# Re-staging of the attention phase: the final-layernorm split and gate logits move one step later, the output projection moves to the head of the next step, and loads and per-engine step order are rearranged

A Trainium2 kernel in raw Bass, reviewed for correctness before it was run.

## The reference

~~~python
import numpy as np
import jax
import jax.numpy as jnp
def _softmax(x, axis=-1):
    return jax.nn.softmax(x, axis=axis)
def _gelu(x):
    return jax.nn.gelu(x, approximate=True)
def _silu(x):
    return jax.nn.silu(x)
def _sigmoid(x):
    return jax.nn.sigmoid(x)
def _layernorm(x, axis=-1, eps=1e-05):
    m = jnp.mean(x, axis=axis, keepdims=True)
    v = jnp.var(x, axis=axis, keepdims=True)
    return (x - m) / jnp.sqrt(v + eps)
def _scatter_add(tgt, idx, src, axis=0):
    return tgt.at[idx].add(src)
def _segment_sum(src, seg, n):
    return jax.ops.segment_sum(src, seg, n)
kernel_name = 'mk_xattn_ffn_d1_seqx_r4_36979a'
def setup_inputs(seed: int=0):
    np.random.seed(seed)
    _w = jnp.asarray
    def _rec_inputs():
        import jax
        import jax.numpy as jnp
        _rk = jax.random.key(seed)
        x = -0.0003929 + 0.9999 * jax.random.normal(jax.random.fold_in(_rk, 1), (8, 256, 256), jnp.float32)
        _lenS = 256 - jax.random.randint(jax.random.fold_in(_rk, 7), (8,), 0, max(1, 256 // 4) + 1, jnp.int32)
        _lenS2 = 256 - jax.random.randint(jax.random.fold_in(_rk, 8), (8,), 0, max(1, 256 // 4) + 1, jnp.int32)
        _ctx_1024P = jax.random.normal(jax.random.fold_in(_rk, 11), (8, 16, 256), jnp.float32)
        _ctx_1024c = jax.random.dirichlet(jax.random.fold_in(_rk, 511), 0.3 * jnp.ones((16,), jnp.float32), (8, 256))
        _ctx_1024t = jnp.einsum('bsk,bkd->bsd', _ctx_1024c, _ctx_1024P)
        _ctx_1024t = _ctx_1024t * jax.lax.rsqrt(jnp.mean(jnp.square(_ctx_1024t)) + 1e-12) * 0.953939
        ctx_1024 = 2.81802e-05 + 1.00001 * (_ctx_1024t + 0.3 * jax.random.normal(jax.random.fold_in(_rk, 611), (8, 256, 256), jnp.float32))
        _validS = jnp.arange(256)[None, :] < _lenS[:, None]
        _validS2 = jnp.arange(256)[None, :] < _lenS2[:, None]
        _causal = jnp.tril(jnp.ones((256, 256), dtype=bool))
        mask_BxSxS2_ff1 = jnp.where(jnp.ones((8, 256, 256), dtype=bool), 1.0, 0.0).astype(jnp.float32)
        mask_BxS2_ff1 = jnp.where(jnp.ones((8, 256), dtype=bool), 1.0, 0.0).astype(jnp.float32)
        return (x, ctx_1024, mask_BxSxS2_ff1, mask_BxS2_ff1)
    x, ctx_1024, mask_BxSxS2_ff1, mask_BxS2_ff1 = _rec_inputs()
    def _L0_xattn_setup():
        import jax, jax.numpy as jnp
        import numpy as np
        key = jax.random.key(seed)
        ks = jax.random.split(key, 5)
        B, S, D = (8, 512, 256)
        return {'query': jax.random.normal(ks[0], (B, S, D), dtype=jnp.float32), 'key': jax.random.normal(ks[1], (B, S, D), dtype=jnp.float32), 'value': jax.random.normal(ks[2], (B, S, D), dtype=jnp.float32), 'cell_mask': jnp.ones((B, S, S), dtype=jnp.float32), 'seq_mask': jnp.ones((B, S), dtype=jnp.float32), 'W_k': jax.random.normal(ks[3], (D, D), dtype=jnp.float32) * (1.0 / np.sqrt(D)), 'b_k': jnp.zeros((D,), dtype=jnp.float32), 'W_o': jax.random.normal(ks[4], (D, D), dtype=jnp.float32) * (1.0 / np.sqrt(D)), 'b_o': jnp.zeros((D,), dtype=jnp.float32)}
    _L0_xattn_all = _L0_xattn_setup()
    _L0_xattn_in = {k: v for k, v in _L0_xattn_all.items() if k in ('W_k', 'b_k', 'W_o', 'b_o')}
    del _L0_xattn_all
    def _L0_ffn_setup():
        import jax, jax.numpy as jnp
        import numpy as np
        EPS = 1e-05
        LN_EPS = 1e-05
        NUM_EXPERTS = 8
        TOP_K = 2
        HIDDEN = 256
        INTER = 512
        def _swiglu(x, wg, wu, wd):
            return jax.nn.silu(x @ wg) * (x @ wu) @ wd
        key = jax.random.key(seed)
        ks = jax.random.split(key, 10)
        B, S, H, I, E = (8, 1024, HIDDEN, INTER, NUM_EXPERTS)
        std_h = 1.0 / np.sqrt(H)
        std_i = 1.0 / np.sqrt(I)
        return {'x': jax.random.normal(ks[0], (B, S, H), dtype=jnp.float32), 'ln_scale': jnp.ones((H,), dtype=jnp.float32), 'ln_bias': jnp.zeros((H,), dtype=jnp.float32), 'gate_w': jax.random.normal(ks[1], (E, H), dtype=jnp.float32) * 0.01, 'Wg': jax.random.normal(ks[2], (E, H, I), dtype=jnp.float32) * std_h, 'Wu': jax.random.normal(ks[3], (E, H, I), dtype=jnp.float32) * std_h, 'Wd': jax.random.normal(ks[4], (E, I, H), dtype=jnp.float32) * std_i, 'sWg': jax.random.normal(ks[5], (H, I), dtype=jnp.float32) * std_h, 'sWu': jax.random.normal(ks[6], (H, I), dtype=jnp.float32) * std_h, 'sWd': jax.random.normal(ks[7], (I, H), dtype=jnp.float32) * std_i}
    _L0_ffn_all = _L0_ffn_setup()
    _L0_ffn_in = {k: v for k, v in _L0_ffn_all.items() if k in ('ln_scale', 'ln_bias', 'gate_w', 'Wg', 'Wu', 'Wd', 'sWg', 'sWu', 'sWd')}
    del _L0_ffn_all
    return {'x': x, 'ctx_1024': ctx_1024, 'mask_BxSxS2_ff1': mask_BxSxS2_ff1, 'mask_BxS2_ff1': mask_BxS2_ff1, 'L0_xattn_W_k': _L0_xattn_in['W_k'], 'L0_xattn_b_k': _L0_xattn_in['b_k'], 'L0_xattn_W_o': _L0_xattn_in['W_o'], 'L0_xattn_b_o': _L0_xattn_in['b_o'], 'L0_ffn_ln_scale': _L0_ffn_in['ln_scale'], 'L0_ffn_ln_bias': _L0_ffn_in['ln_bias'], 'L0_ffn_gate_w': _L0_ffn_in['gate_w'], 'L0_ffn_Wg': _L0_ffn_in['Wg'], 'L0_ffn_Wu': _L0_ffn_in['Wu'], 'L0_ffn_Wd': _L0_ffn_in['Wd'], 'L0_ffn_sWg': _L0_ffn_in['sWg'], 'L0_ffn_sWu': _L0_ffn_in['sWu'], 'L0_ffn_sWd': _L0_ffn_in['sWd']}
def reference(x, ctx_1024, mask_BxSxS2_ff1, mask_BxS2_ff1, L0_xattn_W_k, L0_xattn_b_k, L0_xattn_W_o, L0_xattn_b_o, L0_ffn_ln_scale, L0_ffn_ln_bias, L0_ffn_gate_w, L0_ffn_Wg, L0_ffn_Wu, L0_ffn_Wd, L0_ffn_sWg, L0_ffn_sWu, L0_ffn_sWd):
    import jax
    import jax.numpy as jnp
    def _L0_xattn_ref(query, key, value, cell_mask, seq_mask, W_k, b_k, W_o, b_o):
        import jax, jax.numpy as jnp
        import numpy as np
        k_proj = jnp.einsum('bkd,qd->bkq', key, W_k) + b_k
        scores = jnp.einsum('bqd,bkd->bqk', query, k_proj)
        scores = scores + jnp.log(cell_mask) + jnp.log(seq_mask)[:, None, :]
        p_attn = jax.nn.softmax(scores, axis=-1)
        x = jnp.einsum('bqk,bkd->bqd', p_attn, value)
        return jnp.einsum('bqd,od->bqo', x, W_o) + b_o
    def _L0_ffn_ref(x, ln_scale, ln_bias, gate_w, Wg, Wu, Wd, sWg, sWu, sWd):
        import jax, jax.numpy as jnp
        import numpy as np
        EPS = 1e-05
        LN_EPS = 1e-05
        NUM_EXPERTS = 8
        TOP_K = 2
        HIDDEN = 256
        INTER = 512
        def _swiglu(x, wg, wu, wd):
            return jax.nn.silu(x @ wg) * (x @ wu) @ wd
        B, S, H = x.shape
        xf = x.reshape(-1, H)
        mu = jnp.mean(xf, axis=-1, keepdims=True)
        var = jnp.var(xf, axis=-1, keepdims=True)
        xn = (xf - mu) * jax.lax.rsqrt(var + LN_EPS) * ln_scale + ln_bias
        logits = xn @ gate_w.T
        probs = jax.nn.softmax(logits, axis=-1)
        tk_probs, tk_idx = jax.lax.top_k(probs, TOP_K)
        tk_probs = tk_probs / (jnp.sum(tk_probs, axis=-1, keepdims=True) + EPS)
        onehot = tk_idx[..., None] == jnp.arange(NUM_EXPERTS)[None, None, :]
        w = jnp.sum(tk_probs[..., None] * onehot.astype(tk_probs.dtype), axis=1)
        out = _swiglu(xf, sWg, sWu, sWd)
        for e in range(NUM_EXPERTS):
            out = out + w[:, e:e + 1] * _swiglu(xf, Wg[e], Wu[e], Wd[e])
        return out.reshape(B, S, H)
    x = x + _L0_xattn_ref(_layernorm(x, axis=-1), ctx_1024, ctx_1024, mask_BxSxS2_ff1, mask_BxS2_ff1, L0_xattn_W_k, L0_xattn_b_k, L0_xattn_W_o, L0_xattn_b_o)
    x = x + _L0_ffn_ref(_layernorm(x, axis=-1), L0_ffn_ln_scale, L0_ffn_ln_bias, L0_ffn_gate_w, L0_ffn_Wg, L0_ffn_Wu, L0_ffn_Wd, L0_ffn_sWg, L0_ffn_sWu, L0_ffn_sWd)
    return x
_drawn_inputs = setup_inputs
def setup_inputs(seed=0):
    import zlib
    import numpy as np
    out = dict(_drawn_inputs(seed))
    spreads = {'L0_xattn_b_k': (0.0, 0.1),
     'L0_xattn_b_o': (0.0, 0.1),
     'L0_ffn_ln_scale': (1.0, 0.2),
     'L0_ffn_ln_bias': (0.0, 0.1)}
    factors = {}
    for name, (base, spread) in spreads.items():
        noise = np.random.default_rng([zlib.crc32(name.encode()), seed]).standard_normal(out[name].shape)
        drawn = base * np.exp(spread * noise) if base else spread * noise
        out[name] = jnp.asarray(drawn.astype(out[name].dtype))
    for name, factor in factors.items():
        out[name] = (out[name] * factor).astype(out[name].dtype)
    return out
~~~

## The kernel before

This version passed the check below.

Parts that the change does not touch are left out, as marked.

~~~python
from contextlib import ExitStack
import concourse.bass as bass
from concourse import mybir
from concourse.alu_op_type import AluOpType as ALU
ACT = mybir.ActivationFunctionType
AX = mybir.AxisListType
F32 = mybir.dt.float32
F16 = mybir.dt.float16
BF16 = mybir.dt.bfloat16
I32 = mybir.dt.int32
U32 = mybir.dt.uint32
P = 128
B, S, D = 8, 256, 256
QT = S // P
DC = D // P
T = B * QT
N = B * S
E, TOP_K = 8, 2
I = 512
IC = I // P
CH = D * I // P
ET = N * TOP_K // P + E - 1
ROW = D + 2
LN_EPS = 1e-5
EPS = 1e-5
TINY = 2.0 ** -64
MASKED = -1e30
SX, SW, SG, SH = 2.0 ** 8, 2.0 ** 6, 2.0 ** 8, 4.0
CHUNKS_A = 8
FIRST_CHUNKS = 3
def at_least(eng, sem, count):
    if not (isinstance(count, int) and count <= 0):
        eng.wait_ge(sem, count)
def alone(eng, passed):
    eng.sem_inc(passed, 1)
def xattn_moe_kernel(nc, x, ctx_kd, ctx_dk, cell_mask, seq_mask, wk_t, wo_t, b_o, cols, experts, dispatch, out):
    with ExitStack() as stack:
        def sb(name, shape, dt=F32):
            return stack.enter_context(nc.sbuf_tensor(name, shape, dt))
        def sem(name):
            return stack.enter_context(nc.semaphore(name))
        bank = [stack.enter_context(nc.psum_tensor(f"bank{i}", [P, 512], F32)) for i in range(8)]
# ... lines 43 to 65 left out
        slot = [work[:, i * 512:(i + 1) * 512] for i in range(15)]
        def two(ap):
            return ap.rearrange("p (t d) -> p t d", t=2)
        x_in = [two(slot[0]), two(slot[1])]
# ... lines 70 to 136 left out
        tp_done, pt_ready, a_done, at_ready, o_done = (
            sem("tp_done"), sem("pt_ready"), sem("a_done"), sem("at_ready"), sem("o_done"))
        rinv_ready, x1_ready = sem("rinv_ready"), sem("x1_ready")
        stats_ready, mv_ready, ve_ready, ln_ready, r0_ready, nt_ready = (
            sem("stats_ready"), sem("mv_ready"), sem("ve_ready"), sem("ln_ready"), sem("r0_ready"), sem("nt_ready"))
        dve_passed, pool_passed = sem("dve_passed"), sem("pool_passed")
        row_ready, mvx_ready = sem("row_ready"), sem("mvx_ready")
        xf_ready, st3_ready, mv3_ready, txf_done, xhi_ready, xlo_ready, lg_done = (
            sem("xf_ready"), sem("st3_ready"), sem("mv3_ready"), sem("txf_done"), sem("xhi_ready"),
            sem("xlo_ready"), sem("lg_done"))
        whi_ready, wlo_ready = sem("whi_ready"), sem("wlo_ready")
        route = sem("route")
# ... lines 149 to 162 left out
        def ix(ap, i):
            return ap[bass.ds(i, 1)].rearrange("o p t d -> (o p) t d") if len(ap.shape) == 4 else \
                ap[bass.ds(i, 1)].rearrange("o p d -> (o p) d")
        block = stack.enter_context(nc.Block())
        @block.sync
        def _(sp):
            def load_x(b, q):
                at_least(sp, xln_ready, b - 1)
                at_least(sp, xb_ready, b - 1)
                sp.dma_start(x_in[q], ix(x_v, b)).then_inc(x_loaded[q], 16)
            def load_ctx(b, q):
                at_least(sp, k_done, b - 1)
                sp.dma_start(c_dk[q], ix(dk_v, b)).then_inc(dk_loaded[q], 16)
                at_least(sp, a_done, b - 1)
                sp.dma_start(c_kd[q], ix(kd_v, b)).then_inc(kd_loaded[q], 16)
            def load_mask(b, q):
                at_least(sp, logm_ready, b - 1)
                sp.dma_start(cm[q], ix(cm_v, b)).then_inc(cm_loaded[q], 16)
            def load_seq(b):
                at_least(sp, seqm_ready, b)
                sp.dma_start(sm[:, :], seq_mask[bass.ds(b, 1), :].to_broadcast([P, S])).then_inc(sm_loaded, 16)
            def load_chunk(c, q):
                at_least(sp, wlo_ready, c - 1)
                sp.dma_start(stage[q][:, :], experts[bass.ds(c, 1)].rearrange("o p d -> (o p) d")
                             ).then_inc(w_loaded[q], 16)
            load_x(0, 0)
            sp.dma_start(wk[:, :, :], wk_t.rearrange("(c p) q -> p c q", p=P)).then_inc(consts_in, 16)
            sp.dma_start(col[:, :, :], cols).then_inc(consts_in, 16)
            sp.dma_start(bo[:, :], b_o.to_broadcast([P, D])).then_inc(consts_in, 16)
            load_ctx(0, 0)
            load_mask(0, 0)
            load_seq(0)
            load_x(1, 1)
            sp.dma_start(wo[:, :, :], wo_t.rearrange("(c p) o -> p c o", p=P)).then_inc(consts_in, 16)
            load_chunk(0, 0)
            load_chunk(1, 1)
            load_ctx(1, 1)
            load_mask(1, 1)
            load_chunk(2, 0)
            sp.wait_ge(consts_made, 3)
            third = ET // 3
            for i in range(3):
                sp.dma_start(disp_v[i * third:(i + 1) * third].rearrange("i p r -> p i r"),
                             pad_row.rearrange("p (o r) -> p o r", o=1).to_broadcast([P, third, ROW])
                             ).then_inc(pads_written, 16)
            sp.dma_start(out_v[T], rows[:, T - 1, 0:D]).then_inc(pads_written, 16)
            def loads(b, q):
                load_x(b + 2, q)
                if not isinstance(b, int) or b >= 1:
                    load_ctx(b + 1, 1 - q)
                    load_mask(b + 1, 1 - q)
                    load_seq(b + 1)
                    load_chunk(b + FIRST_CHUNKS - 1, q)
            loads(0, 0)
            load_seq(1)
            loads(1, 1)
            with sp.Fori(0, (B - 2 - 2) // 2) as turn:
                b = sp.snap(turn * 2 + 2)
                loads(b, 0)
                loads(b + 1, 1)
            for b in (B - 2, B - 1, B):
                if b + 1 < B:
                    load_ctx(b + 1, (b + 1) % 2)
                    load_mask(b + 1, (b + 1) % 2)
                    load_seq(b + 1)
                load_chunk(b + FIRST_CHUNKS - 1, b % 2)
            def store_shared(s, q):
                sp.wait_ge(y_ready, s + 1)
                sp.dma_start(ix(out_v, s), y[q]).then_inc(shared_stored[q], 16)
            c0 = FIRST_CHUNKS + CHUNKS_A
            for s in range(2):
                load_chunk(c0 + s, (c0 + s) % 2)
            load_chunk(c0 + 2, c0 % 2)
            store_shared(0, 0)
            with sp.Fori(0, (T - 3 - 1) // 2) as turn:
                s = sp.snap(turn * 2 + 1)
                load_chunk(s + c0 + 2, (c0 + 1) % 2)
                store_shared(s, 1)
                load_chunk(s + c0 + 3, c0 % 2)
                store_shared(s + 1, 0)
            load_chunk(T - 3 + c0 + 2, (c0 + 1) % 2)
            def load_rows(i, q):
                at_least(sp, h_ready, i + T - 3)
# ... lines 246 to 254 left out
            load_rows(3, 3)
            with sp.Fori(0, (ET - 3 - 4) // 4) as turn:
                i = sp.snap(turn * 4 + 4)
                for q in range(4):
                    load_rows(i + q, q)
# ... lines 260 to 262 left out
        def _(pool):
# ... lines 264 to 267 left out
            pool.iota(rows[:, T - 1, D + 1:D + 2].bitcast(I32), pattern=[[1, 1]], base=N, channel_multiplier=1
                      ).then_inc(consts_made, 1)
            pool.memset(ident[:, :], 0.0).then_inc(tri_zero, 1)
            pool.wait_ge(tri_zero, 2)
            pool.affine_select(out=ident[:, :], in_=ident[:, :], compare_op=ALU.not_equal, fill=1.0, base=0,
                               pattern=[[-1, P]], channel_multiplier=1).then_inc(consts_made, 1)
            def residual(b, q):
                pool.wait_ge(x_loaded[q], 8 * (b - q) + 16)
                pool.tensor_tensor(x1[:, bass.ds(b * QT, QT), :], x_in[q],
                                   bo[:, :].rearrange("p (o d) -> p o d", o=1).to_broadcast([P, QT, D]), ALU.add
                                   ).then_inc(xb_ready, 1)
            def keep_row(c):
                pool.wait_ge(xf_ready, c + 1)
                pool.tensor_copy(rows[:, bass.ds(c * QT, QT), 0:D], xf).then_inc(row_ready, 1)
            def masks(b, q):
                pool.wait_ge(logm_made, b + 1)
# ... lines 284 to 302 left out
            pool.iota(desc[:, :, :], pattern=[[-1, E], [0, T]], base=E, channel_multiplier=0,
                      allow_small_or_imprecise_dtypes=True).then_inc(consts_made, 1)
            pool.iota(tile_no[:, :, :], pattern=[[1, ET], [0, E]], base=0, channel_multiplier=0,
                      allow_small_or_imprecise_dtypes=True).then_inc(consts_made, 1)
            residual(2, 0)
            masks(1, 1)
# ... lines 309 to 329 left out
            for k in range(TOP_K):
                pool.wait_ge(w_ready, k + 1)
                for t in range(T):
                    pool.indirect_dma_start(dispatch, bass.IndirectOffsetOnAxis(pos[k][:, t:t + 1], 0),
                                            rows[:, t, :], None).then_inc(rows_sent[k], 16)
            for i in range(2):
                pool.wait_ge(shared_stored[i], 16 * T // 2)
# ... lines 337 to 351 left out
        def _(act):
            act.preload_act_table_set("natural_log_exp_and_others")
            def split_hi(c, q):
                act.wait_ge(w_loaded[q], 8 * (c - q) + 16)
                act.activation(w_hi[:, bass.ds(c * CH, CH)], stage[q][:, :], ACT.Copy, scale=SW
                               ).then_inc(whi_ready, 1)
            def rough_rstd(n, a, z_):
                act.wait_ge(ve_ready, n)
                act.activation(r0[:, a:z_], ve[:, a:z_], ACT.Ln).then_inc(ln_ready, 1)
# ... lines 361 to 368 left out
            def k_out(b):
                act.wait_ge(k_done, b + 1)
                for m in range(DC):
                    e = act.activation(k_t[:, m, :], two(bank[1][:, :])[:, m, :], ACT.Identity, bias=col[:, m, 2:3])
                e.then_inc(kt_ready, 1)
            def x_out(b):
                act.wait_ge(tx_done, b + 1)
                act.activation(x_t, two(bank[0][:, :]), ACT.Copy).then_inc(xt_ready, 1)
            def p_out(c):
                act.wait_ge(tp_done, c + 1)
                act.activation(p_t, two(bank[3][:, :]), ACT.Copy).then_inc(pt_ready, 1)
            def a_out(c):
                act.wait_ge(a_done, c + 1)
                act.activation(a_t, two(bank[4][:, :]), ACT.Copy).then_inc(at_ready, 1)
            def xf_hi(c):
                act.wait_ge(txf_done, c + 1)
                act.activation(xt_hi[:, bass.ds(c * QT, QT), :, :],
                               bank[6][:, :].rearrange("p (t c q) -> p t c q", t=QT, c=DC), ACT.Copy, scale=SX
                               ).then_inc(xhi_ready, 1)
            def logs(b, q):
                act.wait_ge(cm_loaded[q], 8 * (b - q) + 16)
                at_least(act, s_masked, b)
                act.activation(log_m[:, :, :], cm[q], ACT.Ln, bias=tiny[:, :])
                at_least(act, logm_ready, b)
                act.wait_ge(sm_loaded, 16 * b + 16)
                act.activation(sm_log[:, :], sm[:, :], ACT.Ln, bias=tiny[:, :]).then_inc(logm_made, 1)
            act.wait_ge(consts_made, 3)
            rough_rstd(1, 2, 4)
            split_hi(0, 0)
            def step(b, q, first=False, last=False, chunk=True):
                s1 = not isinstance(b, int) or b < B
                s2 = not isinstance(b, int) or 1 <= b <= B
                s3 = not isinstance(b, int) or 2 <= b
                if s2:
                    exps(b - 1, 1 - q)
                if s1:
                    k_out(b)
                if s2:
                    p_out(b - 1)
                if s1:
                    x_out(b)
                if s2:
                    a_out(b - 1)
                if s3 or (isinstance(b, int) and b + 1 < B):
                    rough_rstd(b + 2, 0 if s3 else 2, 4 if (not isinstance(b, int) or b + 1 < B) else 2)
                if s1:
                    logs(b, q)
                if s3:
                    xf_hi(b - 2)
                if not isinstance(b, int) or 1 <= b <= CHUNKS_A:
                    split_hi(b + FIRST_CHUNKS - 1, q)
            step(0, 0)
            split_hi(1, 1)
            split_hi(2, 0)
            step(1, 1)
            with act.Fori(0, (B - 2 - 2) // 2) as turn:
                b = act.snap(turn * 2 + 2)
                step(b, 0)
                step(b + 1, 1)
            for b in range(B - 2, B + 2):
                step(b, b % 2)
            act.wait_ge(ve3_ready, 1)
            act.activation(r03, ve3, ACT.Ln).then_inc(ln_ready, 1)
            act.wait_ge(ln_ready, B + 4)
            act.activation(r03, r03, ACT.Exp, scale=-0.5).then_inc(r03_ready, 1)
            act.wait_ge(d_ready, 1)
            act.activation(expo, tmp, ACT.Exp).then_inc(expo_ready, 1)
            act.preload_act_table(ACT.Silu)
            def silu(n, q):
# ... lines 438 to 444 left out
            def xe_out(i, q):
                act.wait_ge(tg_done, i + 1)
                act.activation(xe_hi[q], bank[6][:, 0:D].rearrange("p (c t) -> p c t", c=DC), ACT.Copy, scale=SX
                               ).then_inc(ghi_ready, 1)
            def y_out(n, r):
                act.wait_ge(d_done, n + 1)
                at_least(act, added, 16 * (n - T - 3))
                act.activation(y[r], bank[5][:, 0:D], ACT.Copy, scale=1.0 / (SH * SW)
                               ).then_inc(y_ready, 1)
            c0 = FIRST_CHUNKS + CHUNKS_A
            silu(0, 0)
            split_hi(c0, c0 % 2)
            def shared(s, q):
                h_out(s - 1)
                silu(s, q)
                split_hi(s + c0, (c0 + q) % 2)
            shared(1, 1)
            shared(2, 0)
# ... lines 463 to 469 left out
            split_hi(T - 1 + c0, (c0 + T - 1) % 2)
            def expert(i, k, more=True, y_too=True):
                h_out(i + T - 1)
                if more:
                    xe_out(i + 1, (k + 1) % 2)
                silu(i + T, k % 2)
                if y_too:
                    y_out(i + T - 1, (k + 3) % 4)
            expert(0, 0, y_too=False)
            act.wait_ge(shared_stored[0], 16 * T // 2)
            act.wait_ge(shared_stored[1], 16 * T // 2)
            for i in range(1, 5):
                expert(i, i % 4)
            with act.Fori(0, (ET - 2 - 5) // 4) as turn:
                i = act.snap(turn * 4 + 5)
                for k in range(4):
                    expert(i + k, (1 + k) % 4)
            expert(ET - 2, (ET - 2) % 4)
            expert(ET - 1, (ET - 1) % 4, more=False)
            h_out(ET + T - 1)
            y_out(ET + T - 1, (ET - 1) % 4)
        @block.vector
        def _(dve):
            def split_lo(c, q):
                dve.wait_ge(whi_ready, c + 1)
                dve.scalar_tensor_tensor(w_lo[:, bass.ds(c * CH, CH)], stage[q][:, :], SW,
                                         w_hi[:, bass.ds(c * CH, CH)], ALU.mult, ALU.subtract
                                         ).then_inc(wlo_ready, 1)
            def seq_penalty(b):
                dve.wait_ge(logm_made, b + 1)
                dve.tensor_scalar(sm[:, :], sm[:, :], 0.0, MASKED, ALU.is_le, ALU.mult).then_inc(smp_ready, 1)
                dve.wait_ge(smp_ready, b + 1)
                dve.tensor_tensor(sm_log[:, :], sm_log[:, :], sm[:, :], ALU.add).then_inc(seqm_ready, 1)
            def add_mask_and_max(c):
                dve.wait_ge(s_done, c + 1)
                dve.wait_ge(logm_ready, c + 1)
                at_least(dve, tp_done, c)
                dve.tensor_tensor(p, two(bank[2][:, :]), log_m[:, :, :], ALU.add).then_inc(s_masked, 1)
                dve.wait_ge(s_masked, c + 1)
                dve.tensor_reduce(nmax[:, :], p, AX.X, ALU.max, negate=True).then_inc(max_ready, 1)
            def norms(n, c, q1, b, q):
                a, z_ = (0 if c is not None else 2), (4 if b is not None else 2)
                if c is not None:
                    dve.wait_ge(p_ready, c + 1)
                    dve.reciprocal(rinv[:, :], sums[q1][:, :]).then_inc(rinv_ready, 1)
                    dve.wait_ge(rinv_ready, c + 1)
                    dve.wait_ge(o_done, c + 1)
                    dve.wait_ge(xb_ready, c + 1)
                    for t in range(QT):
                        i = dve.scalar_tensor_tensor(x1[:, bass.ds(c * QT + t, 1), :].rearrange("p o d -> p (o d)"),
                                                     two(bank[5][:, :])[:, t, :], rinv[:, t:t + 1],
                                                     x1[:, bass.ds(c * QT + t, 1), :].rearrange("p o d -> p (o d)"),
                                                     ALU.mult, ALU.add)
                    i.then_inc(x1_ready, 1)
                if b is not None:
                    dve.wait_ge(x_loaded[q], 8 * (b - q) + 16)
                    alone(dve, dve_passed)
                    for t in range(QT):
                        i = dve.bn_stats(stats[:, 2 + t, :], x_in[q][:, t, :])
                if c is not None:
                    dve.wait_ge(x1_ready, c + 1)
                    alone(dve, dve_passed)
                    for t in range(QT):
                        i = dve.bn_stats(stats[:, t, :], x1[:, bass.ds(c * QT + t, 1), :].rearrange("p o d -> p (o d)"))
                i.then_inc(stats_ready, 1)
                dve.wait_ge(stats_ready, n)
                alone(dve, dve_passed)
                for s in range(a, z_):
                    i = dve.bn_aggr(mv[:, s, :], stats[:, s, :])
                i.then_inc(mv_ready, 1)
                dve.wait_ge(mv_ready, n)
                v = ve[:, a:z_]
                dve.tensor_scalar(v, mv[:, a:z_, 1], LN_EPS, None, ALU.add).then_inc(ve_ready, 1)
                dve.wait_ge(r0_ready, n)
                r = r0[:, a:z_]
                newton(r, v, r2[:, a:z_], rstd[:, a:z_], nt_ready, 3 * (n - 1))
                if c is not None:
                    dve.wait_ge(row_ready, c + 1)
                    for t in range(QT):
                        i = dve.tensor_scalar(xf[:, t, :],
                                              x1[:, bass.ds(c * QT + t, 1), :].rearrange("p o d -> p (o d)"),
                                              mv[:, t, 0:1], rstd[:, t:t + 1], ALU.subtract, ALU.mult)
                    i.then_inc(xf_ready, 1)
                if b is not None:
                    at_least(dve, tx_done, b)
                    for t in range(QT):
                        i = dve.tensor_scalar(xln[:, t, :], x_in[q][:, t, :], mv[:, 2 + t, 0:1],
                                              rstd[:, 2 + t:3 + t], ALU.subtract, ALU.mult)
                    i.then_inc(xln_ready, 1)
            def newton(r, v, t2, res, chain, base):
                dve.tensor_tensor(t2, r, r, ALU.mult).then_inc(chain, 1)
                dve.wait_ge(chain, base + 1)
                dve.scalar_tensor_tensor(t2, t2, -0.5, v, ALU.mult, ALU.mult).then_inc(chain, 1)
                dve.wait_ge(chain, base + 2)
                dve.scalar_tensor_tensor(res, t2, 1.5, r, ALU.add, ALU.mult).then_inc(chain, 1)
                dve.wait_ge(chain, base + 3)
            def xf_stats_and_lo(c):
                dve.wait_ge(xf_ready, c + 1)
                alone(dve, dve_passed)
                for t in range(QT):
                    i = dve.bn_stats(stats3[:, t, :], xf[:, t, :])
                i.then_inc(st3_ready, 1)
                dve.wait_ge(st3_ready, c + 1)
                alone(dve, dve_passed)
                for t in range(QT):
                    i = dve.bn_aggr(mv_xf[:, t, :], stats3[:, t, :])
                i.then_inc(mvx_ready, 1)
                dve.wait_ge(mvx_ready, c + 1)
                dve.tensor_copy(mv3[:, bass.ds(c * QT, QT), :], mv_xf[:, :, :]).then_inc(mv3_ready, 1)
                dve.wait_ge(xhi_ready, c + 1)
                dve.scalar_tensor_tensor(xt_lo[:, bass.ds(c * QT, QT), :, :].rearrange("p t c q -> p (t c q)"),
                                         bank[6][:, :], SX,
                                         xt_hi[:, bass.ds(c * QT, QT), :, :].rearrange("p t c q -> p (t c q)"),
                                         ALU.mult, ALU.subtract).then_inc(xlo_ready, 1)
            norms(1, None, None, 0, 0)
            dve.wait_ge(consts_in, 64)
            for c in range(DC):
                dve.tensor_scalar(gate_bias[:, c, 0:E], col[:, c, 3:3 + E], col[:, c, 0:1], None, ALU.mult)
                i = dve.tensor_scalar(gate_bias[:, c, E:2 * E], col[:, c, 3:3 + E], col[:, c, 1:2], None, ALU.mult)
            i.then_inc(gates_made, 1)
            dve.wait_ge(gates_made, 1)
            dve.tensor_scalar(gate_hi[:, :, :], gate_bias[:, :, 0:E], SG, None, ALU.mult).then_inc(gates_made, 1)
            dve.wait_ge(gates_made, 2)
            dve.scalar_tensor_tensor(gate_lo[:, :, :], gate_bias[:, :, 0:E], SG, gate_hi[:, :, :],
                                     ALU.mult, ALU.subtract).then_inc(gates_made, 1)
            dve.wait_ge(gb_summed, 1)
            dve.tensor_copy(sg_c[:, :, :], bank[7][:, P:P + 2 * E].rearrange("p (a e) -> p a e", a=2)
                            ).then_inc(gb_copied, 1)
            split_lo(0, 0)
            def step(b, q):
                s2 = not isinstance(b, int) or 1 <= b <= B
                s3 = not isinstance(b, int) or 2 <= b
                nxt = not isinstance(b, int) or b + 1 < B
                if s2:
                    add_mask_and_max(b - 1)
                if s3 or nxt:
                    norms(b + 2, b - 2 if s3 else None, q, b + 1 if nxt else None, 1 - q)
                if not isinstance(b, int) or b < B:
                    seq_penalty(b)
                if s3:
                    xf_stats_and_lo(b - 2)
                if not isinstance(b, int) or 1 <= b <= CHUNKS_A:
                    split_lo(b + FIRST_CHUNKS - 1, q)
            step(0, 0)
            split_lo(1, 1)
            split_lo(2, 0)
            step(1, 1)
            with dve.Fori(0, (B - 2 - 2) // 2) as turn:
                b = dve.snap(turn * 2 + 2)
                step(b, 0)
                step(b + 1, 1)
            for b in range(B - 2, B + 2):
                step(b, b % 2)
            count = [0]
            def then(i):
                i.then_inc(route, 1)
                count[0] += 1
                dve.wait_ge(route, count[0])
            def over_experts(ap):
                return ap.rearrange("p (o t) -> p o t", o=1).to_broadcast([P, E, T])
            def over_tiles(ap):
                return ap.rearrange("p (e o) -> p e o", o=1).to_broadcast([P, E, T])
            dve.wait_ge(mv3_ready, B)
            dve.tensor_scalar(ve3, mv3[:, :, 1], LN_EPS, None, ALU.add).then_inc(ve3_ready, 1)
            dve.wait_ge(ve3_ready, 1)
            dve.wait_ge(r03_ready, 1)
            newton(r03, ve3, r23, rs3, route, count[0])
            count[0] += 3
            dve.scalar_tensor_tensor(nm3, mv3[:, :, 0], -1.0, rs3, ALU.mult, ALU.mult)
            then(dve.tensor_scalar(r23, rs3, 1.0 / (SX * SG), None, ALU.mult))
            dve.wait_ge(lg_done, B)
            dve.tensor_tensor(logit, bank[7][:, 0:P].rearrange("p (t e) -> p e t", e=E), over_experts(r23), ALU.mult)
            then(dve.tensor_tensor(tmp, over_tiles(sg_c[:, 0, :]), over_experts(nm3), ALU.mult))
# ... lines 643 to 666 left out
            dve.wait_ge(row_ready, B + 1)
            dve.tensor_scalar(rows[:, :, D], w1, SH / (SX * SW), None, ALU.mult).then_inc(w_ready, 1)
            then(dve.memset(zero_first, 1.0))
            dve.wait_ge(cum_done, 1)
# ... lines 671 to 692 left out
            then(dve.tensor_scalar(te_f[:, 1, :], te_f[:, 0, :], float(E - 1), 3.0 * CH, ALU.min, ALU.mult))
            dve.tensor_scalar(te[:, :], te_f[:, 1, :], 3.0 * CH, None, ALU.add).then_inc(pos_ready, 1)
            def h_mul(n, q, scalar, row=None):
                dve.wait_ge(u_done, n + 1)
                dve.wait_ge(act_ready, n + 1)
# ... lines 698 to 717 left out
            def second_weights():
                dve.wait_ge(rows_sent[0], 16 * T)
                dve.tensor_scalar(rows[:, :, D], w2, SH / (SX * SW), None, ALU.mult).then_inc(w_ready, 1)
            def shared(s, q):
                h_low(s - 1)
# ... lines 723 to 741 left out
            y_shared(T - 2, 0)
            split_lo(T - 1 + c0, (c0 + T - 1) % 2)
            def expert(i, k, more=True):
                h_low(i + T - 1)
                if more:
# ... lines 747 to 751 left out
            for i in range(1, 5):
                expert(i, i % 4)
            with dve.Fori(0, (ET - 2 - 5) // 4) as turn:
                i = dve.snap(turn * 4 + 5)
                for k in range(4):
                    expert(i + k, (1 + k) % 4)
            expert(ET - 2, (ET - 2) % 4)
            expert(ET - 1, (ET - 1) % 4, more=False)
            h_low(ET + T - 1)
        @block.tensor
        def _(pe):
            pe.wait_ge(consts_made, 3)
            def transposes(dst, src):
                for c in range(2):
                    for t in range(2):
                        i = pe.transpose(dst[:, c, t * P:(t + 1) * P], src[:, t, c * P:(c + 1) * P], ident[:, :])
                return i
            def products(dst, lhs, rhs):
                for m in range(2):
                    for c in range(2):
                        i = pe.matmul(dst[:, m, :], lhs[:, c, m * P:(m + 1) * P], rhs[:, c, :],
                                      start=(c == 0), stop=(c == 1))
                return i
            def step(b, q):
                s1 = not isinstance(b, int) or b < B
                s2 = not isinstance(b, int) or 1 <= b <= B
                s3 = not isinstance(b, int) or 2 <= b
                if s1:
                    pe.wait_ge(dk_loaded[q], 8 * (b - q) + 16)
                    at_least(pe, kt_ready, b)
                    products(two(bank[1][:, :]), wk, c_dk[q]).then_inc(k_done, 1)
                if s2:
                    pe.wait_ge(p_ready, b)
                    at_least(pe, pt_ready, b - 1)
                    transposes(two(bank[3][:, :]), p).then_inc(tp_done, 1)
                if s1:
                    pe.wait_ge(xln_ready, b + 1)
                    at_least(pe, xt_ready, b)
                    transposes(two(bank[0][:, :]), xln).then_inc(tx_done, 1)
                if s2:
                    pe.wait_ge(pt_ready, b)
                    pe.wait_ge(kd_loaded[1 - q], 8 * (b - 1 - (1 - q)) + 16)
                    at_least(pe, at_ready, b - 1)
                    products(two(bank[4][:, :]), c_kd[1 - q], p_t).then_inc(a_done, 1)
                if s1:
                    pe.wait_ge(xt_ready, b + 1)
                    pe.wait_ge(kt_ready, b + 1)
                    at_least(pe, s_masked, b)
                    products(two(bank[2][:, :]), x_t, k_t).then_inc(s_done, 1)
                if s3:
                    pe.wait_ge(xf_ready, b - 1)
                    for t in range(QT):
                        for c in range(DC):
                            i = pe.transpose(bank[6][:, (t * DC + c) * P:(t * DC + c + 1) * P],
                                             xf[:, t, c * P:(c + 1) * P], ident[:, :])
                    i.then_inc(txf_done, 1)
                if s2:
                    pe.wait_ge(at_ready, b)
                    at_least(pe, x1_ready, b - 1)
                    products(two(bank[5][:, :]), a_t, wo).then_inc(o_done, 1)
                if s3:
                    pe.wait_ge(xlo_ready, b - 1)
                    for t in range(QT):
                        pair = [(xt_hi, gate_hi), (xt_hi, gate_lo), (xt_lo, gate_hi)]
                        for c in range(DC):
                            for j, (a, g) in enumerate(pair):
                                i = pe.matmul(bank[7][:, bass.ds((b * QT - 2 * QT + t) * E, E)],
                                              a[:, bass.ds(b * QT - 2 * QT + t, 1), c, :].rearrange("p o q -> p (o q)"),
                                              g[:, c, :], start=(c == 0 and j == 0), stop=(c == DC - 1 and j == 2))
                    i.then_inc(lg_done, 1)
            pe.wait_ge(consts_in, 64)
            pe.wait_ge(consts_made, 4)
            pe.wait_ge(gates_made, 3)
            for c in range(DC):
                i = pe.matmul(bank[7][:, P:P + 2 * E], ones, gate_bias[:, c, :], start=(c == 0), stop=(c == DC - 1))
            i.then_inc(gb_summed, 1)
            step(0, 0)
            step(1, 1)
            pe.wait_ge(gb_copied, 1)
            with pe.Fori(0, (B - 2) // 2) as turn:
                b = pe.snap(turn * 2 + 2)
                step(b, 0)
                step(b + 1, 1)
            step(B, 0)
            step(B + 1, 1)
            def three(dst, pairs, last):
                n = len(pairs)
                for j, (a_hi, a_lo, off, width) in enumerate(pairs):
                    for m, (a, w) in enumerate(((a_hi, w_hi), (a_hi, w_lo), (a_lo, w_hi))):
                        i = pe.matmul(dst, a, w[:, bass.ds(off, width)] if not isinstance(off, int)
                                      else w[:, off:off + width], start=(j == 0 and m == 0), stop=(j == n - 1 and m == 2))
                i.then_inc(last, 1)
            def gate_up(n, q, xh, xl, off, between):
                at_least(pe, act_ready, n - 1)
                three(bank[2 * q][:, :], [(xh(c), xl(c), off + c * I, I) for c in range(DC)], g_done)
                between()
                at_least(pe, h_ready, n - 1)
                three(bank[2 * q + 1][:, :], [(xh(c), xl(c), off + CH + c * I, I) for c in range(DC)], u_done)
            def h_trans(n):
                pe.wait_ge(h_ready, n + 1)
                at_least(pe, hlo_ready, n)
                for j in range(IC):
                    i = pe.transpose(bank[4][:, j * P:(j + 1) * P], h[:, j * P:(j + 1) * P], ident[:, :])
                i.then_inc(th_done, 1)
            def rows_trans(i_, k):
                pe.wait_ge(xg_loaded[k], 4 * (i_ - k) + 16)
                at_least(pe, glo_ready, i_)
                for c in range(DC):
                    i = pe.transpose(bank[6][:, c * P:(c + 1) * P], xg[k][:, c * P:(c + 1) * P], ident[:, :])
                i.then_inc(tg_done, 1)
            def down(n, off):
# ... lines 863 to 871 left out
            def count_rows():
# ... lines 873 to 875 left out
                pe.matmul(bank[7][:, 2 * P:3 * P], ones_b[:, :], flat, start=True, stop=True)
                pe.matmul(bank[7][:, 3 * P:4 * P], before[:, :], flat, start=True, stop=True).then_inc(cum_done, 1)
            pe.wait_ge(wlo_ready, FIRST_CHUNKS)
            shared(0, 0, count_rows)
            for s in range(1, 3):
# ... lines 881 to 894 left out
            def offset(i):
                return pe.value_load(te[0:1, bass.ds(i, 1)], min_val=3 * CH, max_val=3 * E * CH)
            def expert(i, k, prev_off, more=True):
                off = offset(i)
                pe.wait_ge(glo_ready, i + 1)
# ... lines 900 to 918 left out
def kernel(**inputs):
# ... lines 920 to 946 left out
    args = [nc.dram_tensor(k, v.shape, _mybir.dt.from_np(v.dtype), kind="ExternalInput").ap()
            for k, v in arrays.items()]
    dispatch = nc.dram_tensor("dispatch", (ET * P, ROW), _mybir.dt.float32, kind="Internal").ap()
    out = nc.dram_tensor("out_0_dram", (N + P, D), _mybir.dt.float32, kind="ExternalOutput").ap()
# ... lines 951 to 954 left out
~~~

## The change

The attention phase is a hand-synchronised software pipeline over eight batches. This version deepens it by one step, so that the output projection of batch b-2 and the transposes, hi/lo split and gate logits of batch b-3 open a step. By then their inputs should already be finished. ACT takes the logs and the exponentials early. DVE computes the statistics of the next x before it needs the projection, and fills the wait for the rough rstd with the sequence penalty. SP splits the two context loads, so each is issued when its own buffer frees.

~~~diff
--- before.py
+++ after.py
@@ -169,11 +169,12 @@
             def load_x(b, q):
                 at_least(sp, xln_ready, b - 1)
                 at_least(sp, xb_ready, b - 1)
                 sp.dma_start(x_in[q], ix(x_v, b)).then_inc(x_loaded[q], 16)
-            def load_ctx(b, q):
+            def load_dk(b, q):
                 at_least(sp, k_done, b - 1)
                 sp.dma_start(c_dk[q], ix(dk_v, b)).then_inc(dk_loaded[q], 16)
+            def load_kd(b, q):
                 at_least(sp, a_done, b - 1)
                 sp.dma_start(c_kd[q], ix(kd_v, b)).then_inc(kd_loaded[q], 16)
             def load_mask(b, q):
                 at_least(sp, logm_ready, b - 1)
@@ -188,17 +189,19 @@
             load_x(0, 0)
             sp.dma_start(wk[:, :, :], wk_t.rearrange("(c p) q -> p c q", p=P)).then_inc(consts_in, 16)
             sp.dma_start(col[:, :, :], cols).then_inc(consts_in, 16)
             sp.dma_start(bo[:, :], b_o.to_broadcast([P, D])).then_inc(consts_in, 16)
-            load_ctx(0, 0)
+            load_dk(0, 0)
             load_mask(0, 0)
             load_seq(0)
             load_x(1, 1)
+            load_kd(0, 0)
             sp.dma_start(wo[:, :, :], wo_t.rearrange("(c p) o -> p c o", p=P)).then_inc(consts_in, 16)
             load_chunk(0, 0)
             load_chunk(1, 1)
-            load_ctx(1, 1)
+            load_dk(1, 1)
             load_mask(1, 1)
+            load_kd(1, 1)
             load_chunk(2, 0)
             sp.wait_ge(consts_made, 3)
             third = ET // 3
             for i in range(3):
@@ -206,33 +209,32 @@
                              pad_row.rearrange("p (o r) -> p o r", o=1).to_broadcast([P, third, ROW])
                              ).then_inc(pads_written, 16)
             sp.dma_start(out_v[T], rows[:, T - 1, 0:D]).then_inc(pads_written, 16)
             def loads(b, q):
-                load_x(b + 2, q)
-                if not isinstance(b, int) or b >= 1:
-                    load_ctx(b + 1, 1 - q)
+                if not isinstance(b, int) or b + 2 < B:
+                    load_x(b + 2, q)
+                if not isinstance(b, int) or 1 <= b < B - 1:
+                    load_dk(b + 1, 1 - q)
                     load_mask(b + 1, 1 - q)
+                load_chunk(b + FIRST_CHUNKS, 1 - q)
+                if not isinstance(b, int) or b + 1 < B:
                     load_seq(b + 1)
-                    load_chunk(b + FIRST_CHUNKS - 1, q)
+                if not isinstance(b, int) or 1 <= b < B - 1:
+                    load_kd(b + 1, 1 - q)
             loads(0, 0)
-            load_seq(1)
             loads(1, 1)
             with sp.Fori(0, (B - 2 - 2) // 2) as turn:
                 b = sp.snap(turn * 2 + 2)
                 loads(b, 0)
                 loads(b + 1, 1)
-            for b in (B - 2, B - 1, B):
-                if b + 1 < B:
-                    load_ctx(b + 1, (b + 1) % 2)
-                    load_mask(b + 1, (b + 1) % 2)
-                    load_seq(b + 1)
-                load_chunk(b + FIRST_CHUNKS - 1, b % 2)
+            loads(B - 2, 0)
+            loads(B - 1, 1)
             def store_shared(s, q):
                 sp.wait_ge(y_ready, s + 1)
                 sp.dma_start(ix(out_v, s), y[q]).then_inc(shared_stored[q], 16)
             c0 = FIRST_CHUNKS + CHUNKS_A
-            for s in range(2):
-                load_chunk(c0 + s, (c0 + s) % 2)
+            load_chunk(c0, c0 % 2)
+            load_chunk(c0 + 1, (c0 + 1) % 2)
             load_chunk(c0 + 2, c0 % 2)
             store_shared(0, 0)
             with sp.Fori(0, (T - 3 - 1) // 2) as turn:
                 s = sp.snap(turn * 2 + 1)
@@ -394,39 +396,37 @@
                 act.activation(sm_log[:, :], sm[:, :], ACT.Ln, bias=tiny[:, :]).then_inc(logm_made, 1)
             act.wait_ge(consts_made, 3)
             rough_rstd(1, 2, 4)
             split_hi(0, 0)
-            def step(b, q, first=False, last=False, chunk=True):
-                s1 = not isinstance(b, int) or b < B
-                s2 = not isinstance(b, int) or 1 <= b <= B
-                s3 = not isinstance(b, int) or 2 <= b
-                if s2:
+            def step(b, q):
+                reg = not isinstance(b, int)
+                if reg or 3 <= b:
+                    xf_hi(b - 3)
+                if reg or b < B:
+                    logs(b, q)
+                if reg or 1 <= b <= B:
                     exps(b - 1, 1 - q)
-                if s1:
+                if reg or 1 <= b <= CHUNKS_A:
+                    split_hi(b + FIRST_CHUNKS - 1, q)
+                if reg or b < B + 2:
+                    rough_rstd(b + 2, 0 if reg or b >= 2 else 2, 4 if reg or b + 1 < B else 2)
+                if reg or 1 <= b <= B:
+                    p_out(b - 1)
+                if reg or b < B:
+                    x_out(b)
                     k_out(b)
-                if s2:
-                    p_out(b - 1)
-                if s1:
-                    x_out(b)
-                if s2:
+                if reg or 1 <= b <= B:
                     a_out(b - 1)
-                if s3 or (isinstance(b, int) and b + 1 < B):
-                    rough_rstd(b + 2, 0 if s3 else 2, 4 if (not isinstance(b, int) or b + 1 < B) else 2)
-                if s1:
-                    logs(b, q)
-                if s3:
-                    xf_hi(b - 2)
-                if not isinstance(b, int) or 1 <= b <= CHUNKS_A:
-                    split_hi(b + FIRST_CHUNKS - 1, q)
             step(0, 0)
             split_hi(1, 1)
             split_hi(2, 0)
             step(1, 1)
-            with act.Fori(0, (B - 2 - 2) // 2) as turn:
-                b = act.snap(turn * 2 + 2)
-                step(b, 0)
-                step(b + 1, 1)
-            for b in range(B - 2, B + 2):
+            step(2, 0)
+            with act.Fori(0, (B - 1 - 3) // 2) as turn:
+                b = act.snap(turn * 2 + 3)
+                step(b, 1)
+                step(b + 1, 0)
+            for b in range(B - 1, B + 3):
                 step(b, b % 2)
             act.wait_ge(ve3_ready, 1)
             act.activation(r03, ve3, ACT.Ln).then_inc(ln_ready, 1)
             act.wait_ge(ln_ready, B + 4)
@@ -506,10 +506,15 @@
                 at_least(dve, tp_done, c)
                 dve.tensor_tensor(p, two(bank[2][:, :]), log_m[:, :, :], ALU.add).then_inc(s_masked, 1)
                 dve.wait_ge(s_masked, c + 1)
                 dve.tensor_reduce(nmax[:, :], p, AX.X, ALU.max, negate=True).then_inc(max_ready, 1)
-            def norms(n, c, q1, b, q):
+            def norms(n, c, q1, b, q, meanwhile=None):
                 a, z_ = (0 if c is not None else 2), (4 if b is not None else 2)
+                if b is not None:
+                    dve.wait_ge(x_loaded[q], 8 * (b - q) + 16)
+                    alone(dve, dve_passed)
+                    for t in range(QT):
+                        i = dve.bn_stats(stats[:, 2 + t, :], x_in[q][:, t, :])
                 if c is not None:
                     dve.wait_ge(p_ready, c + 1)
                     dve.reciprocal(rinv[:, :], sums[q1][:, :]).then_inc(rinv_ready, 1)
                     dve.wait_ge(rinv_ready, c + 1)
@@ -520,13 +525,8 @@
                                                      two(bank[5][:, :])[:, t, :], rinv[:, t:t + 1],
                                                      x1[:, bass.ds(c * QT + t, 1), :].rearrange("p o d -> p (o d)"),
                                                      ALU.mult, ALU.add)
                     i.then_inc(x1_ready, 1)
-                if b is not None:
-                    dve.wait_ge(x_loaded[q], 8 * (b - q) + 16)
-                    alone(dve, dve_passed)
-                    for t in range(QT):
-                        i = dve.bn_stats(stats[:, 2 + t, :], x_in[q][:, t, :])
                 if c is not None:
                     dve.wait_ge(x1_ready, c + 1)
                     alone(dve, dve_passed)
                     for t in range(QT):
@@ -539,8 +539,10 @@
                 i.then_inc(mv_ready, 1)
                 dve.wait_ge(mv_ready, n)
                 v = ve[:, a:z_]
                 dve.tensor_scalar(v, mv[:, a:z_, 1], LN_EPS, None, ALU.add).then_inc(ve_ready, 1)
+                if meanwhile is not None:
+                    meanwhile()
                 dve.wait_ge(r0_ready, n)
                 r = r0[:, a:z_]
                 newton(r, v, r2[:, a:z_], rstd[:, a:z_], nt_ready, 3 * (n - 1))
                 if c is not None:
@@ -562,9 +564,9 @@
                 dve.scalar_tensor_tensor(t2, t2, -0.5, v, ALU.mult, ALU.mult).then_inc(chain, 1)
                 dve.wait_ge(chain, base + 2)
                 dve.scalar_tensor_tensor(res, t2, 1.5, r, ALU.add, ALU.mult).then_inc(chain, 1)
                 dve.wait_ge(chain, base + 3)
-            def xf_stats_and_lo(c):
+            def xf_stats(c):
                 dve.wait_ge(xf_ready, c + 1)
                 alone(dve, dve_passed)
                 for t in range(QT):
                     i = dve.bn_stats(stats3[:, t, :], xf[:, t, :])
@@ -575,8 +577,9 @@
                     i = dve.bn_aggr(mv_xf[:, t, :], stats3[:, t, :])
                 i.then_inc(mvx_ready, 1)
                 dve.wait_ge(mvx_ready, c + 1)
                 dve.tensor_copy(mv3[:, bass.ds(c * QT, QT), :], mv_xf[:, :, :]).then_inc(mv3_ready, 1)
+            def xf_lo(c):
                 dve.wait_ge(xhi_ready, c + 1)
                 dve.scalar_tensor_tensor(xt_lo[:, bass.ds(c * QT, QT), :, :].rearrange("p t c q -> p (t c q)"),
                                          bank[6][:, :], SX,
                                          xt_hi[:, bass.ds(c * QT, QT), :, :].rearrange("p t c q -> p (t c q)"),
@@ -596,30 +599,33 @@
             dve.tensor_copy(sg_c[:, :, :], bank[7][:, P:P + 2 * E].rearrange("p (a e) -> p a e", a=2)
                             ).then_inc(gb_copied, 1)
             split_lo(0, 0)
             def step(b, q):
-                s2 = not isinstance(b, int) or 1 <= b <= B
-                s3 = not isinstance(b, int) or 2 <= b
-                nxt = not isinstance(b, int) or b + 1 < B
-                if s2:
+                reg = not isinstance(b, int)
+                if reg or 1 <= b <= B:
                     add_mask_and_max(b - 1)
-                if s3 or nxt:
-                    norms(b + 2, b - 2 if s3 else None, q, b + 1 if nxt else None, 1 - q)
-                if not isinstance(b, int) or b < B:
-                    seq_penalty(b)
-                if s3:
-                    xf_stats_and_lo(b - 2)
-                if not isinstance(b, int) or 1 <= b <= CHUNKS_A:
+                if reg or 3 <= b:
+                    xf_lo(b - 3)
+                if reg or b < B + 2:
+                    def meanwhile():
+                        if reg or b < B:
+                            seq_penalty(b)
+                    norms(b + 2, b - 2 if reg or b >= 2 else None, q, b + 1 if reg or b + 1 < B else None, 1 - q,
+                          meanwhile)
+                if reg or 2 <= b < B + 2:
+                    xf_stats(b - 2)
+                if reg or 1 <= b <= CHUNKS_A:
                     split_lo(b + FIRST_CHUNKS - 1, q)
             step(0, 0)
             split_lo(1, 1)
             split_lo(2, 0)
             step(1, 1)
-            with dve.Fori(0, (B - 2 - 2) // 2) as turn:
-                b = dve.snap(turn * 2 + 2)
-                step(b, 0)
-                step(b + 1, 1)
-            for b in range(B - 2, B + 2):
+            step(2, 0)
+            with dve.Fori(0, (B - 1 - 3) // 2) as turn:
+                b = dve.snap(turn * 2 + 3)
+                step(b, 1)
+                step(b + 1, 0)
+            for b in range(B - 1, B + 3):
                 step(b, b % 2)
             count = [0]
             def then(i):
                 i.then_inc(route, 1)
@@ -772,11 +778,32 @@
                         i = pe.matmul(dst[:, m, :], lhs[:, c, m * P:(m + 1) * P], rhs[:, c, :],
                                       start=(c == 0), stop=(c == 1))
                 return i
             def step(b, q):
-                s1 = not isinstance(b, int) or b < B
-                s2 = not isinstance(b, int) or 1 <= b <= B
-                s3 = not isinstance(b, int) or 2 <= b
+                reg = not isinstance(b, int)
+                s1, s2, s3, s4 = reg or b < B, reg or 1 <= b <= B, reg or 2 <= b <= B + 1, reg or 3 <= b
+                if s4:
+                    pe.wait_ge(xf_ready, b - 2)
+                    at_least(pe, xlo_ready, b - 3)
+                    for t in range(QT):
+                        for c in range(DC):
+                            i = pe.transpose(bank[6][:, (t * DC + c) * P:(t * DC + c + 1) * P],
+                                             xf[:, t, c * P:(c + 1) * P], ident[:, :])
+                    i.then_inc(txf_done, 1)
+                if s3:
+                    pe.wait_ge(at_ready, b - 1)
+                    at_least(pe, x1_ready, b - 2)
+                    products(two(bank[5][:, :]), a_t, wo).then_inc(o_done, 1)
+                if s4:
+                    pe.wait_ge(xlo_ready, b - 2)
+                    for t in range(QT):
+                        pair = [(xt_hi, gate_hi), (xt_hi, gate_lo), (xt_lo, gate_hi)]
+                        for c in range(DC):
+                            for j, (a, g) in enumerate(pair):
+                                i = pe.matmul(bank[7][:, bass.ds((b * QT - 3 * QT + t) * E, E)],
+                                              a[:, bass.ds(b * QT - 3 * QT + t, 1), c, :].rearrange("p o q -> p (o q)"),
+                                              g[:, c, :], start=(c == 0 and j == 0), stop=(c == DC - 1 and j == 2))
+                    i.then_inc(lg_done, 1)
                 if s1:
                     pe.wait_ge(dk_loaded[q], 8 * (b - q) + 16)
                     at_least(pe, kt_ready, b)
                     products(two(bank[1][:, :]), wk, c_dk[q]).then_inc(k_done, 1)
@@ -797,44 +824,24 @@
                     pe.wait_ge(xt_ready, b + 1)
                     pe.wait_ge(kt_ready, b + 1)
                     at_least(pe, s_masked, b)
                     products(two(bank[2][:, :]), x_t, k_t).then_inc(s_done, 1)
-                if s3:
-                    pe.wait_ge(xf_ready, b - 1)
-                    for t in range(QT):
-                        for c in range(DC):
-                            i = pe.transpose(bank[6][:, (t * DC + c) * P:(t * DC + c + 1) * P],
-                                             xf[:, t, c * P:(c + 1) * P], ident[:, :])
-                    i.then_inc(txf_done, 1)
-                if s2:
-                    pe.wait_ge(at_ready, b)
-                    at_least(pe, x1_ready, b - 1)
-                    products(two(bank[5][:, :]), a_t, wo).then_inc(o_done, 1)
-                if s3:
-                    pe.wait_ge(xlo_ready, b - 1)
-                    for t in range(QT):
-                        pair = [(xt_hi, gate_hi), (xt_hi, gate_lo), (xt_lo, gate_hi)]
-                        for c in range(DC):
-                            for j, (a, g) in enumerate(pair):
-                                i = pe.matmul(bank[7][:, bass.ds((b * QT - 2 * QT + t) * E, E)],
-                                              a[:, bass.ds(b * QT - 2 * QT + t, 1), c, :].rearrange("p o q -> p (o q)"),
-                                              g[:, c, :], start=(c == 0 and j == 0), stop=(c == DC - 1 and j == 2))
-                    i.then_inc(lg_done, 1)
             pe.wait_ge(consts_in, 64)
             pe.wait_ge(consts_made, 4)
             pe.wait_ge(gates_made, 3)
             for c in range(DC):
                 i = pe.matmul(bank[7][:, P:P + 2 * E], ones, gate_bias[:, c, :], start=(c == 0), stop=(c == DC - 1))
             i.then_inc(gb_summed, 1)
             step(0, 0)
             step(1, 1)
+            step(2, 0)
             pe.wait_ge(gb_copied, 1)
-            with pe.Fori(0, (B - 2) // 2) as turn:
-                b = pe.snap(turn * 2 + 2)
-                step(b, 0)
-                step(b + 1, 1)
-            step(B, 0)
-            step(B + 1, 1)
+            with pe.Fori(0, (B - 1 - 3) // 2) as turn:
+                b = pe.snap(turn * 2 + 3)
+                step(b, 1)
+                step(b + 1, 0)
+            for b in range(B - 1, B + 3):
+                step(b, b % 2)
             def three(dst, pairs, last):
                 n = len(pairs)
                 for j, (a_hi, a_lo, off, width) in enumerate(pairs):
                     for m, (a, w) in enumerate(((a_hi, w_hi), (a_hi, w_lo), (a_lo, w_hi))):
~~~

## The check

The check is the build for the chip, then a run in the instruction-level simulator with its race detector on. The run must end, and the outputs must be finite and agree with the reference within bounds. The ways it can end:

A. it passes
B. a data race: two accesses to the same memory (SBUF, PSUM or DRAM) that nothing orders, a PSUM bank conflict among them
C. a semaphore race: a wait that different increments can meet, or an increment or clear that is not ordered with a wait and can change what the wait sees
D. deadlock or hang: instructions wait on each other for ever, whether the build finds the cycle, the simulator stops, or the run times out
E. NaN or inf turns up in an output or on the way
F. wrong values: finite, but they differ from the reference by more than the check allows
G. a read of memory that was never written or still holds another tile's data, or an access out of bounds
H. the build refuses the kernel: no space, an operand or instruction that the hardware rules do not allow, or a check of the builder such as low-precision accumulation
I. the chip stops the program with an error

## The review, before the run

Notation: step b on every engine. PE runs txf(b-3), o(b-2), logits(b-3), k(b), pT(b-1), xT(b), a(b-1), s(b).

**Trip counts.** PE, ACT and DVE run 0, 1, 2 unrolled, then `(B - 1 - 3) // 2` = 2 turns covering 3..6, then 7..10.
- `txf_done`, `xhi_ready`, `xlo_ready` and `lg_done` come from b = 3..10, so 8 each.
- `o_done` comes from 2..9, so 8. `mv3_ready` comes from 2..9, so 8.
- `rough_rstd` and `norms` use n = 1..11 with matching column ranges. `ln_ready` is 11, then 12 = B+4 after ve3.
- SP loads chunks b+3 for b = 0..7, which is 3..10 as before, with parity `1 - q` correct. x 2..7, dk/mask/kd 2..7 and seq 1..7 are each loaded once.

**xf, single buffer (least trust).** DVE step b overwrites xf with batch b-2, while PE now reads batch b-3 in the same step. No direct `txf_done` wait exists. `xf_lo(b - 3)` runs before `norms` and waits for `xhi_ready` ≥ b-2. ACT raises that only after `txf_done` ≥ b-2, so the order holds transitively. Pool's copy is held by `dve.wait_ge(row_ready, c + 1)`.

**Bank 6.** Transposes wait for `at_least(pe, xlo_ready, b - 3)`, which covers the previous DVE read. DVE's read follows ACT's through `xhi_ready`.

**Bank 5 and a_t.** o(b-2) waits for `x1_ready` ≥ b-2, so x1(b-3) has read the bank. `a_out(b-1)` overwrites a_t only after `a_done` ≥ b, and PE issues that after o(b-2) in the same step.

**Banks 0 to 4.** The waits on `xt_ready`, `kt_ready`, `s_masked`, `pt_ready` and `at_ready` are unchanged and still cover the last reader. p, p_t, x_t and k_t are protected by PE order together with the done semaphores.

**Bank 7.** `step(2, 0)` now precedes `pe.wait_ge(gb_copied, 1)`. Its `s4` is false, so it writes no logits and cannot collide with DVE reading the gate sums. The PSUM page of the Trainium skill makes any same-bank, same-quadrant overlap of two engines an error, so this matters.

**Deadlock, step b.**
- ACT `xf_hi(b-3)` needs txf, whose xf came from DVE step b-1.
- `logs(b)` needs `s_masked` ≥ b, the first DVE action of the step.
- `rough_rstd(b+2)` needs DVE's x1(b-2), hence o(b-2). That sits ahead of PE's `xlo_ready` ≥ b-2 wait and needs nothing later than step b-1 of ACT and DVE.
- PE's `xlo_ready` ≥ b-2 needs DVE `xf_lo(b-3)`, ahead of `norms`.
- `meanwhile` needs `logm_made` ≥ b+1 from `logs(b)`, already ahead of `rough_rstd`.
- `norms` ends on `tx_done` ≥ b+1, which needs `exps(b-1)` and nothing later in DVE step b.

No cycle appears. Pool's code is partly unseen, but x1, xf and the sequence penalty stay in the same DVE steps. `seq_penalty` only moves earlier.

**SP blocking.** `load_chunk(b+3)` waits for `wlo_ready` ≥ b+2, met by DVE step b-1 for b ≥ 2, and by `split_lo(1, 1)` and `split_lo(2, 0)` right after DVE step 0 for b = 0 and 1. `load_kd(b+1)` waits for `a_done` ≥ b, and kd(b+1) is not needed until PE step b+2. Reused DMA semaphores are incremented again only after their earlier wait was consumed.

**norms reorder.** `stats_ready` still rides on the last bn_stats, in order after the x statistics. stats, mv, ve, r0 and rstd are reused only after the DVE waits on their own chains.

**Handover to the expert phase.** PE leaves step 10 having waited for `xlo_ready` ≥ 8 and `xf_ready` ≥ 8. Earlier it passed `at_ready`, `pt_ready`, `kt_ready` and `xt_ready` ≥ 8. Every bank is drained.

**Indices and numerics.** `b * QT - 3 * QT + t` starts at 0 for b = 3. The arithmetic is unchanged, and nothing is read before its first write.

Remaining doubt: slot aliases in unseen lines, and a few more register expressions per loop.

A 0.87, B 0.05, C 0.01, D 0.04, E 0.005, F 0.01, G 0.005, H 0.01, I 0.00.

Forecast: A

## The result

The version passed the check.

## Which parts matter

Each of these was run through the same check:

- the change without its part at lines 617 to 836 (from `with dve.Fori(0, (B - 2 - 2) // 2) as turn:`) of the kernel before: was refused by the build ("IndexError: For AP AP { tensor: Py(0x7f0c4bb2ee80), offset: Int(0), ap: BoxedI64Pairs([[4096, 128], [256, 16], [128, 2], [1, 128]]), const_val: None, runtime_checks: RuntimeChecks(None), dep_tracking_offset: None }, index DynSlice for dimension 1 may be out of range: dim.start bounded by [Some(-2), 2] may be negative. This range may be overly conservative - you can refine it with nc.s_assert_within/ge/le() /   line 491, in xattn_moe_kernel: @block.vector /   line 624, in _: step(b, 0)")

## Why

The change holds because each hand-over that moved still has a semaphore chain, and because the loops over `step` start at the first trip where every stage is legal. Pool's body is left out in part and the body of `exps` entirely, so chains through them rest on the pass.

**First register trip.** In `step`, `reg` turns on every stage, so a loop over a register must start at b = 3. The new loops do this with `step(2, 0)` unrolled and `b = dve.snap(turn * 2 + 3)`. Two turns cover 3 to 6, and `range(B - 1, B + 3)` covers 7 to 10.

The run with a part left out decides this point. With the old loop, `b = dve.snap(turn * 2 + 2)` lets `xf_lo(b - 3)` reach c = -1, so `bass.ds(c * QT, QT)` starts at -2. The refusal says "dim.start bounded by [Some(-2), 2] may be negative", under `step(b, 0)` in the vector block. `step(b, 0)` takes b = 2 and 4 there, which gives exactly -2 to 2. The build stopped there, so that run shows nothing about PE order.

**The single xf buffer.** On DVE, `xf_lo(b - 3)` stands before `norms`, which overwrites xf with batch b-2. On PE, the transposes of batch b-3 open the same step. `xf_lo` waits on `dve.wait_ge(xhi_ready, c + 1)`. ACT raises that only after `act.wait_ge(txf_done, c + 1)`, so PE has finished reading xf. Pool's reader is held by `dve.wait_ge(row_ready, c + 1)`.

A second chain orders the same pair. Before it writes xf, `norms` waits for `o_done` of batch b-2, and PE issues that projection after the transposes of batch b-3 in the same step. Moving `xf_lo` after `norms` would therefore not by itself leave the overwrite unordered (not run).

**Projection before logits on PE.** `products(two(bank[5][:, :]), a_t, wo)` stands before `pe.wait_ge(xlo_ready, b - 2)`. DVE's `norms` needs `o_done` for batch b-2. PE can supply it from `at_ready` and `x1_ready` of the step before.

With the logits first on PE and `xf_lo` after `norms` on DVE, PE would wait for `xlo_ready`. Its raiser would sit behind a DVE wait for `o_done`, itself behind PE's wait: a cycle (not run).

**Bank 5 and a_t.** `at_least(pe, x1_ready, b - 2)` shows that DVE has read batch b-3 out of bank 5. ACT rewrites a_t in `a_out(b-1)` after `a_done` reaches b. PE raises that after the projection in the same step, and the TensorE page of the Trainium skill says matmuls complete in program order.

**Bank 6.** `at_least(pe, xlo_ready, b - 3)` repeats a wait that PE already passed in the previous step's logits, where `xlo_ready` had to reach (b-1)-2. The DVE read is therefore over, and it follows ACT's read through `xhi_ready`.

**Bank 7 at the start.** `step(2, 0)` now runs before `pe.wait_ge(gb_copied, 1)`. With b = 2, `s4` is false and no logits are written there. The first logits come at b = 3, after the wait.

**Counts.** Stages at b-3 run for b = 3 to 10, so `lg_done` reaches 8, which is B. `rough_rstd` runs for n = 1 to 11, so `ln_ready` reaches 11; the `Ln` of `ve3` makes it 12, and `act.wait_ge(ln_ready, B + 4)` is met.

**Unsettled.** No run tests the PE reorder, the split of `load_dk` from `load_kd`, or the `meanwhile` placement alone. Nothing shown says whether the kernel became faster.

## On a chip

No chip run is shown; the pass covers the build, the simulated values and the simulator's race detector. The ScalarE page of the Trainium skill reports measured `exp` errors of up to 165 ULP from the activation tables, and nothing shown says whether the simulator models them, so a near tie in the top-2 routing could fall differently on a chip.

## The review in hindsight

The forecast was right. The step it trusted least was the xf buffer: the review saw that "No direct `txf_done` wait exists", then closed the hazard through `xhi_ready`, using the place of `xf_lo(b - 3)` before `norms`. It did not note that the wait for `o_done` orders the same pair. Its count "0, 1, 2 unrolled" and its remark that the index "starts at 0 for b = 3" are the points that the refused run bears out, at the matching index of `xt_lo` on DVE; it never reached PE's.

Two places are weaker than they read. "Every bank is drained" is too broad. DVE reads the logits with `dve.tensor_tensor(logit, bank[7][:, 0:P]...` after `dve.wait_ge(lg_done, B)`, so PE's waits up to step 10 do not show bank 7 read. The later writes by `count_rows` to that bank depend on waits in lines left out.

The line on banks 0 to 4 calls the waits unchanged and lists p, p_t, x_t and k_t together. ACT's order around them did change, and the review does not work out each pair.

## What to carry to other kernels

When a stage of a hand-synchronised pipeline moves a step later, work out the first register trip that makes every index non-negative and unroll up to it; the refused build shows a start of -2 from a loop that began one step early. For a single buffer whose reader moves into the writer's step, look for a chain of waits that ends at the reader and stands before the write in the writer's own code order. Recount each semaphore's final value against the waits after the loop.
